# A change to a kernel

A Trainium2 kernel in Tile for eight cores. Each change is traced through the code before it is run; then its result is given, and at the end why.

## The inputs

From the reference program:

~~~python
kernel_name = 'mk_rec_standalone_d1_rec_r8_0680d7'
_drawn_inputs = setup_float32
def setup_float32(seed: int=0):
    np.random.seed(seed)
    _w = jnp.asarray
    def _rec_inputs():
        import jax
        import jax.numpy as jnp
        _rk = jax.random.key(0)
        r_x = -0.000154849 + 1.00019 * jax.random.normal(jax.random.fold_in(_rk, 1), (2048, 40, 64), jnp.float32)
        return r_x
    r_x = _rec_inputs()
    def _L0_rec_setup():
        import jax, jax.numpy as jnp
        import numpy as np
        N_FEATURE = 40
        EMBED_DIM = 64
        HIDDEN = 64
        OUT_DIM = 1
        BATCH = 256
        _ROW, _COL = np.triu_indices(N_FEATURE, k=1)
        ROW = jnp.asarray(_ROW)
        COL = jnp.asarray(_COL)
        key = jax.random.key(0)
        ks = jax.random.split(key, 7)
        s_e = 1.0 / np.sqrt(EMBED_DIM)
        s_h = 1.0 / np.sqrt(HIDDEN)
        return {'x': jax.random.normal(ks[0], (BATCH, N_FEATURE, EMBED_DIM), jnp.float32), 'W1': jax.random.uniform(ks[1], (HIDDEN, EMBED_DIM), jnp.float32, -s_e, s_e), 'b1': jax.random.uniform(ks[2], (HIDDEN,), jnp.float32, -s_e, s_e), 'W2': jax.random.uniform(ks[3], (1, HIDDEN), jnp.float32, -s_h, s_h), 'b2': jax.random.uniform(ks[4], (1,), jnp.float32, -s_h, s_h), 'Wl': jax.random.uniform(ks[5], (OUT_DIM, EMBED_DIM), jnp.float32, -s_e, s_e), 'bl': jax.random.uniform(ks[6], (OUT_DIM,), jnp.float32, -s_e, s_e)}
    _L0_rec_all = _L0_rec_setup()
    _L0_rec_in = {k: v for k, v in _L0_rec_all.items() if k in ('W1', 'b1', 'W2', 'b2', 'Wl', 'bl')}
    del _L0_rec_all
    return {'r_x': r_x, 'L0_rec_W1': _L0_rec_in['W1'], 'L0_rec_b1': _L0_rec_in['b1'], 'L0_rec_W2': _L0_rec_in['W2'], 'L0_rec_b2': _L0_rec_in['b2'], 'L0_rec_Wl': _L0_rec_in['Wl'], 'L0_rec_bl': _L0_rec_in['bl']}
def setup_float32(seed=0):
    import zlib
    import numpy as np
    out = dict(_drawn_inputs(seed))
    spreads = {}
    factors = {}
    for name, (base, spread) in spreads.items():
        noise = np.random.default_rng([zlib.crc32(name.encode()), seed]).standard_normal(out[name].shape)
        drawn = base * np.exp(spread * noise) if base else spread * noise
        out[name] = jnp.asarray(drawn.astype(out[name].dtype))
    for name, factor in factors.items():
        out[name] = (out[name] * factor).astype(out[name].dtype)
    return out
def setup_inputs():
    return {k: jnp.asarray(v).astype(jnp.bfloat16) for k, v in setup_float32(0).items()}
~~~

## The kernel

This version passes the check below.

~~~python
from concourse import mybir
from concourse.masks import make_identity
AF = mybir.ActivationFunctionType
OP = mybir.AluOpType
BF = mybir.dt.bfloat16
F32 = mybir.dt.float32
ET = mybir.EngineType
AX = mybir.AxisListType
NF, E, H, NB = 40, 64, 64, 128
BLK = 8
TILE = 24
GROUPS = (32, 32, 22)
NG = len(GROUPS)
NGB = sum(GROUPS)
PIECES = ((0, 4), (4, 8), (8, 16), (16, 24), (24, 32), (32, 40))
XI = (range(0, 4), range(28, 36), range(36, 40))
PF = range(4, 28)
NH = 14
ND, NP = 7, 5
def input_shard_spec():
    return {"r_x": (("core_a", "core_b", "hbm"), None, None)}
def _streams():
    dve, pool = [], []
    for lo, hi in ((0, 8), (8, 16), (16, 24), (24, 32), (32, 40)):
        for i in XI[0]:
            j = max(lo, i + 1)
            dve.append((i, j, hi - j))
    inner = [(i, j) for i in XI[1] for j in range(i + 1, NF)]
    first = 42
    def runs(pairs):
        out = []
        for i, j in pairs:
            if out and out[-1][0] == i and out[-1][1] + out[-1][2] == j:
                out[-1][2] += 1
            else:
                out.append([i, j, 1])
        return [tuple(r) for r in out]
    dve += runs(inner[:first])
    dve += [(i, PF.start, len(PF)) for i in XI[1]]
    dve += runs(inner[first:])
    dve += runs([(i, j) for i in XI[2] for j in range(i + 1, NF)])
    dve += [(i, PF.start, len(PF)) for i in XI[2]]
    for lo, hi in ((4, 8), (8, 16), (16, 28)):
        for i in range(PF.start, hi - 1):
            j = max(lo, i + 1)
            pool.append((i, j, hi - j))
    seen = {frozenset((i, j)) for lst in (dve, pool) for i, j0, n in lst for j in range(j0, j0 + n)}
    assert len(seen) == sum(n for lst in (dve, pool) for _, _, n in lst) == NF * (NF - 1) // 2
    return dve, pool
def _cut(pieces, most):
    out, used = [], 0
    for i, j0, n in pieces:
        while n:
            m = min(n, TILE - used % TILE)
            if m > most:
                edge = BLK - used % BLK
                m = min(m, edge if 2 * edge > BLK else edge + BLK)
            out.append((used // TILE, used % TILE, i, j0, m))
            used, j0, n = used + m, j0 + m, n - m
    return out, used
def kernel(tc, ins, outs):
    nc = tc.nc
    x, out = ins["r_x"], outs[0]
    W1, b1, W2, Wl, bl = (ins["L0_rec_" + k] for k in ("W1", "b1", "W2", "Wl", "bl"))
    with (
        tc.sbuf_pool(name="const", bufs=1) as cp,
        tc.sbuf_pool(name="pr0", bufs=ND) as prd,
        tc.sbuf_pool(name="pr1", bufs=NP) as prp,
        tc.sbuf_pool(name="hid", bufs=NH) as hp,
        tc.sbuf_pool(name="small", bufs=2) as smp,
        tc.psum_pool(name="za", bufs=2) as zap,
        tc.psum_pool(name="zd", bufs=1) as zdp,
        tc.psum_pool(name="xi", bufs=1) as xip,
        tc.psum_pool(name="lg", bufs=1) as lgp,
        tc.manual_schedule(engines={ET.PE, ET.Activation, ET.DVE, ET.Pool}),
    ):
        xs = cp.tile([128, 2, NF, E], BF, name="xs")
        xv = x[:, :, :].rearrange("(h b) i e -> b h i e", b=NB)
        w1r = cp.tile([64, 2, E], BF, name="w1r")
        wc = cp.tile([128, 3], BF, name="wc")
        def column(eng, k, v):
            for r in range(2):
                eng.dma_start(out=wc[64 * r : 64 * r + 64, k : k + 1], in_=v.rearrange("(h f) -> h f", f=1))
        blh = cp.tile([128, 1], BF, name="blh")
        nc.gpsimd.dma_start(out=w1r[:], in_=W1[:, :].rearrange("h (o e) -> h o e", o=1).to_broadcast([64, 2, E]))
        column(nc.gpsimd, 0, b1[:])
        for lo, hi in PIECES:
            nc.sync.dma_start(out=xs[:, :, lo:hi, :], in_=xv[:, :, lo:hi, :])
        column(nc.sync, 1, W2[:, :].rearrange("o h -> (o h)"))
        column(nc.sync, 2, Wl[:, :].rearrange("o h -> (o h)"))
        idn = cp.tile([128, 128], BF, name="idn")
        make_identity(nc, idn[:])
        nc.gpsimd.dma_start(out=blh[:], in_=bl[:].rearrange("(h o) -> h o", o=1).to_broadcast([128, 1]))
        idf = cp.tile([128, 128], F32, name="idf")
        warm = cp.tile([128, 128], BF, name="warm")
        nc.vector.memset(warm[:], 0.0)
        act0 = cp.tile([1, 1], F32, name="act0")
        nc.vector.memset(act0[:], 0.0)
        nc.scalar.activation(act0[:], act0[:], AF.Exp)
        w2w = cp.tile([128, 63], BF, name="w2w")
        wlw = cp.tile([128, 63], BF, name="wlw")
        w2m = cp.tile([128, 64], BF, name="w2m")
        w2b = cp.tile([128, 2], BF, name="w2b")
        wlb = cp.tile([128, 2], BF, name="wlb")
        for t in (w2w, wlw, w2m, w2b, wlb):
            nc.vector.memset(t[:], 0.0)
        wz = zap.tile([128, 2, 512], F32, name="zt", tag="zt")
        wide = warm[:, 0:1].to_broadcast([128, 512])
        def warm_up(k):
            for _ in range(k):
                nc.tensor.matmul(wz[:, 0, :], warm[:], wide, start=True, stop=True)
        warm_up(5)
        xT = cp.tile([128, NF, NB], BF, name="xT")
        w1t = cp.tile([128, H], BF, name="w1t")
        b1f = cp.tile([128, 1], F32, name="b1f")
        nb1 = cp.tile([128, 1], F32, name="nb1")
        gm = cp.tile([128, 2, NG], F32, name="gm")
        gdn = cp.tile([128, 2, 2, NG], F32, name="gdn")
        dcut, npd = _cut(_streams()[0], 11)
        pcut, npp = _cut(_streams()[1], TILE)
        assert npd % BLK == 0
        last_d = -(-npd // BLK)
        NBLK = last_d + -(-npp // BLK)
        now = [0]
        free = {"pe": 2600, "act": 1700, "dve": 800, "pool": 4100}
        LAT = 150
        INF = 10**9
        trans = [INF] * len(PIECES)
        copied = [INF] * len(PIECES)
        src = {}
        feat = [INF] * NF
        st = dict(tp=0, w=0, wdone=INF, wprep=INF, xi=0, d=0, p=0, dtime=0, z=0, zdr=None, lg=0, lgfree=INF, tail=0, zdfree=INF, lgfill=0)
        xi_ready = INF
        xi_t = [None]
        prt = {}
        pr_free = {0: [0] * ND, 1: [0] * NP}
        left = {}
        ready = []
        za = []
        za_free = [INF, INF]
        zd = None
        h = {}
        blocks = []
        lg = {}
        sm_tasks = {"pe": [], "act": [], "dve": []}
        def arrive(k):
            return 1250 + 96 * PIECES[k][1] + 1000
        def copy_piece(k, eng):
            lo, hi = PIECES[k]
            (nc.vector.tensor_copy if eng == "dve" else nc.scalar.copy)(xT[:, lo:hi, :], src[k])
            d = (67 if eng == "dve" else 107) * (hi - lo) + 60
            copied[k] = now[0] + d + LAT
            for f in range(lo, hi):
                feat[f] = copied[k]
            if k == 5:
                st["zdfree"] = copied[k]
            if k == 4:
                st["lgfree"] = copied[k]
            return d
        def transpose_piece(k):
            lo, hi = PIECES[k]
            if k == 0:
                xi_t[0] = xip.tile([128, 8, NB], BF, name="xit", tag="xi")
                v = xi_t[0][:, 0 : hi - lo, :]
            elif k % 2:
                v = zdp.tile([128, 8, NB], BF, name="zx", tag="zd")[:, 0 : hi - lo, :]
            else:
                v = lgp.tile([128, 2, 8, NB], BF, name="lgx", tag="lg")[:, 0, 0 : hi - lo, :]
            src[k] = v
            fill(v, range(lo, hi))
            d = (hi - lo) * (107 if now[0] < 4000 else 54)
            if k == 1:
                warm_up(3)
                d += 3 * 427
            trans[k] = now[0] + (hi - lo) * 107 + LAT if k < 2 else now[0] + d + LAT
            return d
        def fill(v, fs):
            for q, f in enumerate(fs):
                for r in range(2):
                    nc.tensor.transpose(v[64 * r : 64 * r + 64, q, :], xs[:, r, f, :], idn[:], tile_position=(0, 64 * r))
        def weights_pe():
            wq = zap.tile([128, 2, 512], F32, name="zt", tag="zt")
            st["wp"] = wq[:].bitcast(BF)[:, 0, 0:64]
            nc.tensor.transpose(st["wp"], w1r[:].rearrange("h k e -> h (k e)"), idn[0:64, 0:64])
            st["wdone"] = now[0] + 110 + LAT
            return 110
        def weights_act():
            nc.scalar.copy(w1t[:], st["wp"])
            st["wprep"] = now[0] + 104 + LAT
            za_free[:] = [st["wprep"], st["wprep"]]
            sm_tasks["act"].append([4700, bias_act])
            sm_tasks["dve"].append([4700, bias_dve])
            return 104
        def bias_act():
            nc.scalar.copy(b1f[:], wc[:, 0:1])
            return 53
        def bias_dve():
            nc.vector.tensor_scalar(nb1[:], wc[:, 0:1], -1.0, 0.0, OP.mult, OP.add)
            return 69
        def weights_pool():
            nc.gpsimd.tensor_copy(idf[:], idn[:])
            nc.gpsimd.tensor_copy(w2w[:, 31:32], wc[:, 1:2])
            nc.gpsimd.tensor_copy(wlw[:, 31:32], wc[:, 2:3])
            nc.gpsimd.tensor_copy(w2m[:, 32:64], wc[:, 1:2].to_broadcast([128, 32]))
            for r in range(2):
                nc.gpsimd.tensor_copy(w2b[64 * r : 64 * r + 64, r : r + 1], wc[64 * r : 64 * r + 64, 1:2])
                nc.gpsimd.tensor_copy(wlb[64 * r : 64 * r + 64, r : r + 1], wc[64 * r : 64 * r + 64, 2:3])
            return 1000
        def product(w):
            cut, key = (dcut, "d") if w == 0 else (pcut, "p")
            k, off, i, j0, m = cut[st[key]]
            if (w, k) not in prt:
                prt[w, k] = (prp if w else prd).tile([128, TILE, NB], BF, name=f"pr{w}", tag=f"pr{w}")
                pr_free[w].pop(0)
                total = npp if w else npd
                left[w, k] = min(3, -(-(total - k * TILE) // BLK))
            t = prt[w, k]
            xj = xT[:, j0 : j0 + m, :]
            if w:
                nc.gpsimd.tensor_tensor(t[:, off : off + m, :], xT[:, i : i + 1, :].to_broadcast([128, m, NB]), xj, OP.mult)
                d = 142 + 243 * m
            else:
                s = i - XI[st["xi"]].start
                nc.vector.tensor_tensor(t[:, off : off + m, :], xi_t[0][:, s : s + 1, :].to_broadcast([128, m, NB]), xj, OP.mult)
                d = 69 + 67 * m
            st[key] += 1
            total = npp if w else npd
            a, b = k * TILE + off, k * TILE + off + m
            for blk in range(a // BLK, -(-total // BLK)):
                end = min(blk * BLK + BLK, total)
                if a < end <= b:
                    ready.append((now[0] + d + LAT, w, blk, end - blk * BLK))
                elif end > b:
                    break
            return d
        def product_ready(w):
            cut, key = (dcut, "d") if w == 0 else (pcut, "p")
            if st[key] >= len(cut):
                return INF
            k, off, i, j0, m = cut[st[key]]
            t = max(feat[j0 + m - 1], feat[j0])
            if w == 0:
                if i not in XI[st["xi"]]:
                    return INF
                t = max(t, xi_ready_box[0])
            else:
                t = max(t, feat[i])
            if (w, k) not in prt:
                if not pr_free[w]:
                    return INF
                t = max(t, pr_free[w][0])
            return t
        xi_ready_box = [INF]
        def view(w, blk):
            return prt[w, blk * BLK // TILE], blk * BLK % TILE
        def z_matmuls(dst, w, blk, size, rs):
            t, b = view(w, blk)
            m = size // 2
            for c in range(2):
                for hh in range(2):
                    for r in rs:
                        p = 64 * c + 32 * hh
                        nc.tensor.matmul(
                            dst(r)[p : p + 32, : m * NB], w1t[64 * r : 64 * r + 64, 32 * hh : 32 * hh + 32],
                            t[64 * r : 64 * r + 64, b + c * m : b + c * m + m, :].rearrange("p a b -> p (a b)"),
                            start=True, stop=True, tile_position=(64 * r, p))
        def take(full):
            for q, (tt, w, blk, size) in enumerate(ready):
                if tt <= now[0] and (size == BLK or not full):
                    return ready.pop(q)
            return None
        def z_act():
            za_free.pop(0)
            _, w, blk, size = take(False)
            n = len(blocks)
            blocks.append((w, blk, size, False))
            z = zap.tile([128, 2, 512], F32, name="zt", tag="zt")
            k = 2 if st["lgfree"] > now[0] and n > BLK and n < NGB else 1
            for _ in range(k):
                z_matmuls(lambda r: z[:, r, :], w, blk, size, (0, 1))
            za.append((now[0] + 250 * k + LAT, n, z))
            return 250 * k
        def relu_act():
            TR.append(now[0])
            _, n, z = za.pop(0)
            w, blk, size, _ = blocks[n]
            m = size // 2
            ht = hp.tile([128, 2, 4, NB], BF, name="h", tag="h")
            nc.scalar.activation(ht[:, :, :m, :].rearrange("p r a b -> p r (a b)"), z[:, :, : m * NB], AF.Relu, bias=b1f[:, 0:1])
            d = 145 + 107 * size
            h[n] = [ht, now[0] + d + LAT]
            za_free.append(now[0] + d + LAT)
            return d
        def z_dve():
            if st["zdr"] is None:
                _, w, blk, size = take(True)
                st["zdr"] = [len(blocks), 0]
                blocks.append((w, blk, size, True))
            n, r = st["zdr"]
            w, blk, size, _ = blocks[n]
            z = zdp.tile([128, 512], F32, name="zd", tag="zd")
            z_matmuls(lambda r: z[:], w, blk, size, (r,))
            st["zdfree"] = INF
            st["zdz"] = (now[0] + 250 + LAT, n, r, z)
            return 250
        def relu_dve():
            _, n, r, z = st.pop("zdz")
            if r == 0:
                h[n] = [hp.tile([128, 2, 4, NB], BF, name="h", tag="h"), INF]
            hv = h[n][0][:, r].rearrange("p a b -> p (a b)")
            if n < NGB:
                nc.vector.tensor_tensor(hv, z[:], nb1[:].to_broadcast([128, 512]), OP.max)
            else:
                nc.vector.tensor_scalar(hv, z[:], b1f[:, 0:1], 0.0, OP.add, OP.max)
            d = 600
            if r == 1:
                h[n][1] = now[0] + d + LAT
                st["zdr"] = None
            else:
                st["zdr"][1] = 1
            st["zdfree"] = now[0] + d + LAT
            return d
        def relu_dve_whole():
            _, n, z = za.pop(0)
            w, blk, size, _ = blocks[n]
            blocks[n] = (w, blk, size, True)
            m = size // 2
            ht = hp.tile([128, 2, 4, NB], BF, name="h", tag="h")
            hv, zv = ht[:, :, :m, :].rearrange("p r a b -> p r (a b)"), z[:, :, : m * NB]
            if n < NGB:
                nc.vector.tensor_tensor(hv, zv, nb1[:].rearrange("p (o f) -> p o f", o=1).to_broadcast([128, 2, m * NB]), OP.max)
            else:
                nc.vector.tensor_scalar(hv, zv, b1f[:, 0:1], 0.0, OP.add, OP.max)
            d = 130 + 133 * size
            h[n] = [ht, now[0] + d + LAT]
            za_free.append(now[0] + d + LAT)
            return d
        def hid_count():
            return len(h) + len(za)
        def lg_ready():
            n = st["lg"]
            if n >= len(blocks) or n not in h:
                return INF
            if n < NGB:
                return max(h[n][1], st["lgfree"])
            return max(h[n][1], st.get("lgrfree", INF))
        def used(n):
            w, blk, size, _ = blocks[n]
            k = blk * BLK // TILE
            left[w, k] -= 1
            if left[w, k] == 0:
                pr_free[w].append(now[0] + 250 + LAT)
        def lg_block():
            n = st["lg"]
            st["lg"] += 1
            w, blk, size, dv = blocks[n]
            t, b = view(w, blk)
            ht = h.pop(n)[0]
            m = size // 2
            if n >= NGB:
                a = lgr()
                for q in range(m):
                    for r in range(2):
                        s0 = (n - NGB) * BLK + 2 * q
                        nc.tensor.matmul(a[:, r, s0 : s0 + 2], ht[:, r, q, :], w2b[:], start=True, stop=True)
                return 27 * size
            g = 0
            while n >= sum(GROUPS[: g + 1]):
                g += 1
            size_g, first = GROUPS[g], sum(GROUPS[:g])
            if n == first:
                lg[g] = lgp.tile([128, 2, 512], F32, name="lgt", tag="lg")
                lg[g, 0] = lg[g, 1] = 0
            row = size_g - 1 - lg[g, 1] if dv else lg[g, 0]
            lg[g, int(dv)] += 1
            last = n == first + size_g - 1
            nd = lg[g, 1]
            a = lg[g]
            for u in range(2):
                for v in range(2):
                    nc.tensor.matmul(
                        a[32 * v : 32 * v + 32, u, :], w2w[64 * u : 64 * u + 64, 31 - row : 63 - row],
                        ht[64 * u : 64 * u + 64, v, :, :].rearrange("p a b -> p (a b)"),
                        start=n == first, stop=last and nd == 0, tile_position=(64 * u, 32 * v))
                    nc.tensor.matmul(
                        a[64 + 32 * v : 96 + 32 * v, u, :], wlw[64 * u : 64 * u + 64, 31 - row : 63 - row],
                        t[64 * u : 64 * u + 64, b + 4 * v : b + 4 * v + 4, :].rearrange("p a b -> p (a b)"),
                        start=n == first, stop=last, tile_position=(64 * u, 64 + 32 * v))
            used(n)
            d = 250
            if last:
                if nd:
                    c0 = 32 - (size_g - nd)
                    for u in range(2):
                        for v in range(2):
                            nc.tensor.matmul(
                                a[32 * v : 32 * v + 32, u, :], w2m[64 * u : 64 * u + 64, c0 : c0 + 32],
                                wc[64 * u : 64 * u + 64, 0:1].to_broadcast([64, 512]),
                                start=False, stop=True, tile_position=(64 * u, 32 * v))
                    d += 250
                st["lgfree"] = INF
                softmax(g, now[0] + d + LAT)
            return d
        def lgr():
            if "lgr" not in lg:
                lg["lgr"] = xip.tile([128, 4, 128], F32, name="lgr", tag="xi")
            return lg["lgr"]
        def s_ready():
            n = max(st["tail"], NGB)
            st["tail"] = n
            return st.get("lgrfree", INF) if n < len(blocks) else INF
        def s_block():
            n = st["tail"]
            st["tail"] += 1
            w, blk, size, _ = blocks[n]
            t, b = view(w, blk)
            m, a = size // 2, lgr()
            for q in range(m):
                for u in range(2):
                    s0 = (n - NGB) * BLK + 2 * q + u
                    nc.tensor.matmul(a[:, 2:4, s0], t[:, b + u * m + q, :], wlb[:], start=True, stop=True)
            used(n)
            return 27 * size
        def softmax(g, t0):
            a, K = lg[g], GROUPS[g]
            ev = smp.tile([128, 2, 512], F32, name="ev", tag="ev")
            e = smp.tile([128, 2, 4, 2, 32], F32, name="e", tag="e")
            ess = [smp.tile([128, 256], F32, name=f"es{q}", tag=f"es{q}") for q in range(4)]
            s = {"n": 0}
            def evac():
                nc.scalar.copy(ev[:], a[:])
                s["tt"] = lgp.tile([128, 2, 4, 128], F32, name="tt", tag="lg")
                for uu in range(2):
                    for q in (0, 2):
                        sm_tasks["pe"].append([now[0] + 905 + LAT, transposes(uu, q)])
                return 905
            def transposes(u, q0):
                def go():
                    for q in (q0, q0 + 1):
                        nc.tensor.transpose(s["tt"][:, u, q, :], ev[:, u, 128 * q : 128 * q + 128], idf[:])
                    s["n"] += 1
                    if s["n"] == 4:
                        sm_tasks["dve"].append([now[0] + 430 + LAT, biggest])
                    return 430
                return go
            def biggest():
                lv = s["tt"][:].rearrange("p c q (w r k) -> p w r (c q) k", w=2, r=2)[:, 0, :, :, :K]
                nc.vector.tensor_reduce(gm[:, :, g : g + 1], lv, axis=AX.XY, op=OP.max, negate=True)
                d = 60 + 16 * K
                for r in range(2):
                    sm_tasks["act"].append([now[0] + d + LAT, exps(r)])
                return d
            def exps(r):
                def go():
                    lv = s["tt"][:].rearrange("p c q (w r k) -> p w r q c k", w=2, r=2)[:, 0, r, :, :, :K]
                    nc.scalar.activation(e[:, r, :, :, :K], lv, AF.Exp, bias=gm[:, r, g : g + 1], accum_out=gdn[:, 0, r, g : g + 1])
                    d = 240 + 7 * K
                    sm_tasks["dve"].append([now[0] + d + LAT, sums(r)])
                    return d
                return go
            def sums(r):
                def go():
                    sv = s["tt"][:, r].rearrange("p q (w k) -> p w q k", w=2)[:, 1]
                    if K == 32:
                        nc.vector.scalar_tensor_tensor(
                            ess[r][:].rearrange("p (q k) -> p q k", q=4), sv, blh[:, 0:1], e[:, r].rearrange("p q c k -> p q (c k)"),
                            OP.add, OP.mult, accum_out=gdn[:, 1, r, g : g + 1])
                    else:
                        ec = gn2
                        for c in range(2):
                            nc.vector.scalar_tensor_tensor(
                                ess[2 * r + c][:, 0 : 4 * K].rearrange("p (q k) -> p q k", q=4), sv[:, :, 32 * c : 32 * c + K], blh[:, 0:1],
                                e[:, r, :, c, :K], OP.add, OP.mult, accum_out=ec[:, r, c : c + 1])
                        nc.vector.tensor_tensor(gdn[:, 1, r, g : g + 1], ec[:, r, 0:1], ec[:, r, 1:2], OP.add)
                    d = 130 + 8 * K + (200 if K < 32 else 0)
                    if r == 1:
                        st["lgfree"] = now[0] + d + LAT + 400
                        if g == NG - 1:
                            sm_tasks["dve"].append([now[0] + d + 60, combine1])
                    return d
                return go
            sm_tasks["act"].append([t0, evac])
        gn2 = cp.tile([128, 2, 2], F32, name="gn2")
        mx = cp.tile([128, 2, 1], F32, name="mx")
        df = cp.tile([128, 2, NG], F32, name="df")
        wt = cp.tile([128, 2, NG], F32, name="wt")
        dn = cp.tile([128, 2, 2, NG], F32, name="dn")
        sm = cp.tile([128, 2, 2], F32, name="sm")
        def combine1():
            nc.vector.tensor_reduce(mx[:], gm[:], axis=AX.X, op=OP.min)
            nc.vector.tensor_tensor(df[:], mx[:].to_broadcast([128, 2, NG]), gm[:], OP.subtract)
            sm_tasks["act"].append([now[0] + 300 + LAT, combine2])
            return 300
        def combine2():
            nc.scalar.activation(wt[:], df[:], AF.Exp)
            sm_tasks["dve"].append([now[0] + 200 + LAT, combine3])
            return 100
        def combine3():
            for q in range(2):
                nc.vector.tensor_tensor(dn[:, q], wt[:], gdn[:, q], OP.mult)
            nc.vector.tensor_reduce(sm[:].rearrange("p a (b o) -> p a b o", o=1), dn[:], axis=AX.X, op=OP.add)
            return 400
        def due(lst):
            return next((q for q, s in enumerate(lst) if s[0] <= now[0]), None)
        def soon(lst, d):
            return any(now[0] < s[0] <= now[0] + d for s in lst)
        def new_zd(nready):
            if st["zdfree"] <= now[0] and st["zdr"] is None and hid_count() < NH - 1 and nready >= 2 and len(blocks) < NBLK - 2:
                if any(q[0] <= now[0] and q[3] == BLK for q in ready):
                    return z_dve()
            return None
        def pick_pe():
            t = now[0]
            if not st["w"] and st["tp"] >= 1 and t >= 3150 and (st["tp"] >= 2 or t > 3400):
                st["w"] = 1
                return weights_pe()
            if st["tp"] < 1 and arrive(0) > t:
                return None
            nready = sum(1 for q in ready if q[0] <= t)
            urgent = len(za) == 0
            if urgent and za_free and za_free[0] <= t and nready and hid_count() < NH - 1:
                return z_act()
            if st["zdr"] is not None and st["zdr"][1] == 1 and st["zdfree"] <= t:
                return z_dve()
            q = due(sm_tasks["pe"])
            if q is not None and not urgent:
                return sm_tasks["pe"].pop(q)[1]()
            if not urgent:
                d = new_zd(nready)
                if d:
                    return d
            if za_free and za_free[0] <= t and nready and hid_count() < NH - 1:
                return z_act()
            k = st["tp"]
            if k < len(PIECES) and arrive(k) <= t:
                ok = copied[k - 2] if k >= 3 else 0
                if ok <= t:
                    st["tp"] += 1
                    d = transpose_piece(k)
                    if k == 0:
                        xi_ready_box[0] = t + d + LAT
                    return d
            d = new_zd(nready)
            if d:
                return d
            q = due(sm_tasks["pe"])
            if q is not None:
                return sm_tasks["pe"].pop(q)[1]()
            if lg_ready() <= t:
                return lg_block()
            if s_ready() <= t:
                return s_block()
            if st["xi"] < len(XI) - 1 and st["d"] < len(dcut) and dcut[st["d"]][2] not in XI[st["xi"]]:
                if st["dtime"] <= t:
                    st["xi"] += 1
                    xi_t[0] = xip.tile([128, 8, NB], BF, name="xit", tag="xi")
                    fs = XI[st["xi"]]
                    fill(xi_t[0][:, 0 : len(fs), :], fs)
                    xi_ready_box[0] = t + 54 * len(fs) + LAT
                    return 54 * len(fs)
            return None
        def pick_copy(eng):
            for k in range(len(PIECES)):
                if copied[k] == INF and trans[k] <= now[0]:
                    return copy_piece(k, eng)
            return None
        def pick_act():
            if st["w"] == 1 and st["wdone"] <= now[0]:
                st["w"] = 2
                return weights_act()
            q = due(sm_tasks["act"])
            if q is not None:
                return sm_tasks["act"].pop(q)[1]()
            if soon(sm_tasks["act"], 200):
                return None
            if za and za[0][0] <= now[0]:
                return relu_act()
            return pick_copy("act")
        def pick_dve():
            t = now[0]
            can_p = product_ready(0) <= t
            if not (can_p and len(ready) < 2):
                d = pick_copy("dve")
                if d:
                    return d
            q = due(sm_tasks["dve"])
            if q is not None:
                return sm_tasks["dve"].pop(q)[1]()
            can_r = "zdz" in st and st["zdz"][0] <= t
            if can_r and not (can_p and len(ready) < 3):
                return relu_dve()
            if st["d"] == len(dcut) and za and za[0][0] <= t and free["act"] > t + 250:
                return relu_dve_whole()
            if soon(sm_tasks["dve"], 300) and len(ready) > 4:
                return None
            if can_p and not ("zdz" in st and st["zdz"][0] <= t + (400 if len(ready) > 8 else 150) and len(ready) > 4):
                d = product(0)
                st["dtime"] = t + d + LAT
                if st["d"] == len(dcut):
                    st["lgrfree"] = t + d + LAT
                return d
            return None
        def pick_pool():
            if st["p"] == 3 and "idf" not in st:
                if now[0] < 6400:
                    return None
                st["idf"] = 1
                return weights_pool()
            return product(1) if product_ready(1) <= now[0] else None
        TR = []
        picks = (("pe", pick_pe), ("act", pick_act), ("dve", pick_dve), ("pool", pick_pool))
        while st["lg"] < NBLK or st["tail"] < NBLK or any(sm_tasks.values()):
            for eng, pick in picks:
                if free[eng] <= now[0]:
                    d = pick()
                    if d:
                        free[eng] = now[0] + d
            now[0] += 10
            assert now[0] < 200000, (st, za_free, len(blocks), hid_count(), sm_tasks)
        print("MODEL", now[0], len(TR), st["dtime"], [q[4] for q in dcut])
        a, n = lg["lgr"], NF * (NF - 1) // 2 - NGB * BLK
        tm = smp.tile([128, 2, 1], F32, name="tm")
        nc.vector.tensor_reduce(tm[:], a[:, 0:2, :n], axis=AX.X, op=OP.max, negate=True)
        nm = smp.tile([128, 2, 1], F32, name="nm")
        nc.vector.tensor_tensor(nm[:], tm[:], mx[:], OP.min)
        dm = smp.tile([128, 2, 1], F32, name="dm")
        nc.vector.tensor_tensor(dm[:], nm[:], mx[:], OP.subtract)
        e = smp.tile([128, 2, 128], F32, name="e2", tag="e2")
        es = smp.tile([128, 2, 128], F32, name="es2", tag="es2")
        td = smp.tile([128, 2, 2], F32, name="td")
        wl = smp.tile([128, 2], F32, name="wl")
        td2 = smp.tile([128, 2, 2], F32, name="td2")
        for r in range(2):
            nc.scalar.activation(e[:, r, :n], a[:, r, :n], AF.Exp, bias=nm[:, r, :], accum_out=td[:, 0, r : r + 1])
            if r == 0:
                nc.scalar.activation(wl[:], dm[:].rearrange("p r o -> p (r o)"), AF.Exp)
        nc.vector.scalar_tensor_tensor(es[:, 0, :n], a[:, 2, :n], blh[:, 0:1], e[:, 0, :n], OP.add, OP.mult, accum_out=td[:, 1, 0:1])
        nc.vector.tensor_tensor(td2[:], sm[:], wl[:].rearrange("p (o r) -> p o r", o=1).to_broadcast([128, 2, 2]), OP.mult)
        nc.vector.scalar_tensor_tensor(es[:, 1, :n], a[:, 3, :n], blh[:, 0:1], e[:, 1, :n], OP.add, OP.mult, accum_out=td[:, 1, 1:2])
        ts = smp.tile([128, 2, 2], F32, name="ts")
        nc.vector.tensor_tensor(ts[:], td[:], td2[:], OP.add)
        yb = smp.tile([128, 2], BF, name="yb")
        rc = smp.tile([128, 2], F32, name="rc")
        nc.vector.reciprocal(rc[:], ts[:, 0])
        nc.vector.tensor_tensor(yb[:], ts[:, 1], rc[:], OP.mult)
        yp = lgp.tile([2, 128], BF, name="yp", tag="lg")
        nc.tensor.transpose(yp[:], yb[:], idn[:])
        mine = smp.tile([2, 128], BF, name="mine")
        nc.vector.tensor_copy(mine[:], yp[:])
        every = smp.tile([2, 8, 128], BF, name="every")
        with tc.collective(replica_groups=[list(range(8))], shared_outs=[every[:]], sems=1) as cc:
            (recv,) = cc.sems
            inc = cc.remote_dma_broadcast_einops(every[:], mine[:], remote_sem=recv, repeat="R p f -> S p R f")
            cc.wait_inc(recv, inc, acquire=[every[:]])
        nc.sync.dma_start(out=out[:, :].rearrange("(r p f) o -> p r (f o)", r=8, p=2), in_=every[:])
~~~

## The check

Each version is built for the chip and then run in the instruction-level simulator with its race detector on. The run must end, and the outputs must be finite and agree with the reference within bounds. A version can fail by a data race, a semaphore race, a deadlock, NaN or inf, wrong values, a read of memory that it has not written, or a refusal by the build. The simulator fills memory that was never written with NaN and refuses most reads of bytes that still belong to an earlier tile. Tile gives a tile its slot at its first write; tiles of one tag take their slots in the order in which the code first writes them, while other ready work may be reordered; a deadlock over slots is found when the kernel is built. The race detector takes semaphore waits and drains, with what follows from them, as order. Queue order serves between TensorE's matmuls and transposes, except in the row-tile case below; on another engine it does not order a compute instruction's write after an earlier compute instruction's read, whatever the distance. It also counts as data races, when nothing orders them, two engines on one PSUM bank and 32-partition quadrant, reads included; two matmuls from different row tiles of one tiling mode into one bank and quadrant; and two Pool instructions in which different Q7 cores both read or both write the same 16 partitions, the cores being counted from each operand's start partition. A wait on an engine's compute instruction covers its earlier compute instructions. Most reads of SBUF or PSUM bytes last written under another tensor's name are refused, padding included.

## Change 1, to the kernel above

~~~diff
--- before.py
+++ after.py
@@ -168,12 +168,11 @@
                 v = lgp.tile([128, 2, 8, NB], BF, name="lgx", tag="lg")[:, 0, 0 : hi - lo, :]
             src[k] = v
             fill(v, range(lo, hi))
-            d = (hi - lo) * (107 if now[0] < 4000 else 54)
+            trans[k] = whole((hi - lo) * (107 if now[0] < 4000 else 54), 64) + LAT
             if k == 1:
                 warm_up(3)
-                d += 3 * 427
-            trans[k] = now[0] + (hi - lo) * 107 + LAT if k < 2 else now[0] + d + LAT
-            return d
+                whole(3 * 427, 64)
+            return 10
         def fill(v, fs):
             for q, f in enumerate(fs):
                 for r in range(2):
@@ -182,8 +181,8 @@
             wq = zap.tile([128, 2, 512], F32, name="zt", tag="zt")
             st["wp"] = wq[:].bitcast(BF)[:, 0, 0:64]
             nc.tensor.transpose(st["wp"], w1r[:].rearrange("h k e -> h (k e)"), idn[0:64, 0:64])
-            st["wdone"] = now[0] + 110 + LAT
-            return 110
+            st["wdone"] = whole(110, 64) + LAT
+            return 10
         def weights_act():
             nc.scalar.copy(w1t[:], st["wp"])
             st["wprep"] = now[0] + 104 + LAT
@@ -253,12 +252,31 @@
         xi_ready_box = [INF]
         def view(w, blk):
             return prt[w, blk * BLK // TILE], blk * BLK % TILE
+        rt = [0, 0]
+        ZT = 240
+        def whole(d, k):
+            t = max(now[0], *rt) + (0 if st.get("mode", k) == k else 108)
+            st["mode"] = k
+            rt[:] = [t + d, t + d]
+            return t + d
+        def halves(k=1):
+            t = now[0] + (0 if st.get("mode", 32) == 32 else 108)
+            st["mode"] = 32
+            order = (0, 1) if rt[0] <= rt[1] else (1, 0)
+            for r in order:
+                rt[r] = max(t, rt[r]) + k * ZT
+            return order, max(rt)
+        def half(r):
+            t = now[0] + (0 if st.get("mode", 32) == 32 else 108)
+            st["mode"] = 32
+            rt[r] = max(t, rt[r]) + ZT
+            return rt[r]
         def z_matmuls(dst, w, blk, size, rs):
             t, b = view(w, blk)
             m = size // 2
-            for c in range(2):
-                for hh in range(2):
-                    for r in rs:
+            for r in rs:
+                for c in range(2):
+                    for hh in range(2):
                         p = 64 * c + 32 * hh
                         nc.tensor.matmul(
                             dst(r)[p : p + 32, : m * NB], w1t[64 * r : 64 * r + 64, 32 * hh : 32 * hh + 32],
@@ -276,10 +294,11 @@
             blocks.append((w, blk, size, False))
             z = zap.tile([128, 2, 512], F32, name="zt", tag="zt")
             k = 2 if st["lgfree"] > now[0] and n > BLK and n < NGB else 1
+            order, end = halves(k)
             for _ in range(k):
-                z_matmuls(lambda r: z[:, r, :], w, blk, size, (0, 1))
-            za.append((now[0] + 250 * k + LAT, n, z))
-            return 250 * k
+                z_matmuls(lambda r: z[:, r, :], w, blk, size, order)
+            za.append((end + LAT, n, z))
+            return 10
         def relu_act():
             TR.append(now[0])
             _, n, z = za.pop(0)
@@ -301,8 +320,8 @@
             z = zdp.tile([128, 512], F32, name="zd", tag="zd")
             z_matmuls(lambda r: z[:], w, blk, size, (r,))
             st["zdfree"] = INF
-            st["zdz"] = (now[0] + 250 + LAT, n, r, z)
-            return 250
+            st["zdz"] = (half(r) + LAT, n, r, z)
+            return 10
         def relu_dve():
             _, n, r, z = st.pop("zdz")
             if r == 0:
@@ -344,12 +363,13 @@
             if n < NGB:
                 return max(h[n][1], st["lgfree"])
             return max(h[n][1], st.get("lgrfree", INF))
-        def used(n):
+        h_end = [0]
+        def used(n, end):
             w, blk, size, _ = blocks[n]
             k = blk * BLK // TILE
             left[w, k] -= 1
             if left[w, k] == 0:
-                pr_free[w].append(now[0] + 250 + LAT)
+                pr_free[w].append(end + LAT)
         def lg_block():
             n = st["lg"]
             st["lg"] += 1
@@ -363,7 +383,8 @@
                     for r in range(2):
                         s0 = (n - NGB) * BLK + 2 * q
                         nc.tensor.matmul(a[:, r, s0 : s0 + 2], ht[:, r, q, :], w2b[:], start=True, stop=True)
-                return 27 * size
+                h_end[0] = whole(27 * size, 128)
+                return 10
             g = 0
             while n >= sum(GROUPS[: g + 1]):
                 g += 1
@@ -376,7 +397,8 @@
             last = n == first + size_g - 1
             nd = lg[g, 1]
             a = lg[g]
-            for u in range(2):
+            order, end = halves()
+            for u in order:
                 for v in range(2):
                     nc.tensor.matmul(
                         a[32 * v : 32 * v + 32, u, :], w2w[64 * u : 64 * u + 64, 31 - row : 63 - row],
@@ -386,21 +408,20 @@
                         a[64 + 32 * v : 96 + 32 * v, u, :], wlw[64 * u : 64 * u + 64, 31 - row : 63 - row],
                         t[64 * u : 64 * u + 64, b + 4 * v : b + 4 * v + 4, :].rearrange("p a b -> p (a b)"),
                         start=n == first, stop=last, tile_position=(64 * u, 64 + 32 * v))
-            used(n)
-            d = 250
+            used(n, end)
             if last:
                 if nd:
                     c0 = 32 - (size_g - nd)
-                    for u in range(2):
+                    order, end = halves()
+                    for u in order:
                         for v in range(2):
                             nc.tensor.matmul(
                                 a[32 * v : 32 * v + 32, u, :], w2m[64 * u : 64 * u + 64, c0 : c0 + 32],
                                 wc[64 * u : 64 * u + 64, 0:1].to_broadcast([64, 512]),
                                 start=False, stop=True, tile_position=(64 * u, 32 * v))
-                    d += 250
                 st["lgfree"] = INF
-                softmax(g, now[0] + d + LAT)
-            return d
+                softmax(g, end + LAT)
+            return 10
         def lgr():
             if "lgr" not in lg:
                 lg["lgr"] = xip.tile([128, 4, 128], F32, name="lgr", tag="xi")
@@ -419,8 +440,9 @@
                 for u in range(2):
                     s0 = (n - NGB) * BLK + 2 * q + u
                     nc.tensor.matmul(a[:, 2:4, s0], t[:, b + u * m + q, :], wlb[:], start=True, stop=True)
-            used(n)
-            return 27 * size
+            end = whole(27 * size, 128)
+            used(n, end)
+            return 10
         def softmax(g, t0):
             a, K = lg[g], GROUPS[g]
             ev = smp.tile([128, 2, 512], F32, name="ev", tag="ev")
@@ -439,9 +461,10 @@
                     for q in (q0, q0 + 1):
                         nc.tensor.transpose(s["tt"][:, u, q, :], ev[:, u, 128 * q : 128 * q + 128], idf[:])
                     s["n"] += 1
+                    end = whole(430, 128)
                     if s["n"] == 4:
-                        sm_tasks["dve"].append([now[0] + 430 + LAT, biggest])
-                    return 430
+                        sm_tasks["dve"].append([end + LAT, biggest])
+                    return 10
                 return go
             def biggest():
                 lv = s["tt"][:].rearrange("p c q (w r k) -> p w r (c q) k", w=2, r=2)[:, 0, :, :, :K]
@@ -514,7 +537,7 @@
             if not st["w"] and st["tp"] >= 1 and t >= 3150 and (st["tp"] >= 2 or t > 3400):
                 st["w"] = 1
                 return weights_pe()
-            if st["tp"] < 1 and arrive(0) > t:
+            if st["tp"] < 1 and arrive(0) > t or min(rt) > t:
                 return None
             nready = sum(1 for q in ready if q[0] <= t)
             urgent = len(za) == 0
@@ -538,7 +561,7 @@
                     st["tp"] += 1
                     d = transpose_piece(k)
                     if k == 0:
-                        xi_ready_box[0] = t + d + LAT
+                        xi_ready_box[0] = trans[0]
                     return d
             d = new_zd(nready)
             if d:
@@ -556,8 +579,8 @@
                     xi_t[0] = xip.tile([128, 8, NB], BF, name="xit", tag="xi")
                     fs = XI[st["xi"]]
                     fill(xi_t[0][:, 0 : len(fs), :], fs)
-                    xi_ready_box[0] = t + 54 * len(fs) + LAT
-                    return 54 * len(fs)
+                    xi_ready_box[0] = whole(54 * len(fs), 64) + LAT
+                    return 10
             return None
         def pick_copy(eng):
             for k in range(len(PIECES)):
~~~

### Trace

1. Hunks in order.
 - `transpose_piece`: `trans[k]` comes from `whole(...)` and it returns 10. Tags xi, zd, lg, with the same transposes and three warm-ups into `wz`.
 - `weights_pe`: `wdone` from `whole`. Tag zt.
 - New `rt`, `whole`, `halves`, `half`. `z_matmuls` puts `r` outermost.
 - `z_act`: clock and row order; `z_dve`: clock. Tags zt, zd.
 - `used(n, end)`, `lg_block`, `s_block`: clock, and row order `u in order`. Tags lg, xi.
 - `transposes.go`: `end` from `whole`.
 - `pick_pe`: gate `min(rt) > t`; `xi_ready_box` set from `trans[0]` and, at the refill, from `whole`.
 No shape, pool or operand changes. What changes is the emission order and the order of row tiles.

2. Names. `whole`, `halves` and `half` are closures defined after `transpose_piece` but before the `while` loop that calls anything, so they are bound. `rt[:] =` and `rt[r] =` mutate a list, so no rebinding is needed. `used` has two callers, and both pass `end`. In `lg_block`, `order, end` is assigned before `used(n, end)`, and the tail branch returns before that with `h_end[0]`. No name is unbound.

3. Does putting `r` outermost, or order (1, 0), bring two row tiles into one bank and quadrant? In `z_act`, `dst(r)` is `z[:, r, :]`, 512 fp32, exactly one 2 KiB bank: row tile 0 writes bank 0 and row tile 64 writes bank 1. The Trainium skill's PSUM page bars different row tiles only from the same bank. With k = 2 the order is r0, r1, r0, r1 or r1, r0, r1, r0, and each bank still sees one row tile. In `lg_block`, `a[..., u, :]` likewise ties row tile u to bank u, and the `w2m` correction uses the same u. Banks: zt 4, zd 1, xi 1, lg 2, eight in all, so live tiles share none.

4. `z_dve` sends both row tiles into the one zd bank, one per call. `st["zdfree"] = INF` holds off the next `z_dve` until `relu_dve` is emitted. The new zd tile must then wait for that relu, which waited for the matmuls before it. The semaphore chain orders the two row tiles.

5. Accumulation flags under order (1, 0). `start=n==first` clears a bank by quadrants. w2w matmuls cover quadrants 0 and 1 and wlw matmuls quadrants 2 and 3, each once per (u, v). Every bank and quadrant has one opening matmul, whichever u is first. The w2m matmul comes after all of them with `start=False`. Sums are unaffected.

6. First trips by hand. `arrive(0)` = 2634, so piece 0 goes at 2640: rt = 3068, trans[0] = 3218. At 3070 piece 1 (arrive 3018): trans[1] = 3498 + 150 = 3648, warm-ups to 4779. At 3150 weights, ahead of the gate: end 4889, wdone 5039. PE order is piece 1, warm-ups, weights.

7. Could the first z tile take `wz`'s slot before the later warm-ups, a slot cycle? The first block needs `(0, 1, 7)`, which reads feature 7, so piece 1 is already copied. `za_free` is INF until `weights_act` at about 5040. The three warm-ups are always emitted earlier, which rules out the cycle.

8. Can `lg_block` read `w2w` before `weights_pool` fills column 31, giving zeros? ACT copies piece 0 at 3220 and DVE copies piece 1 at 3650, copied at 4128. Pool runs (4,5,3), (5,6,2), (6,7,1) at 871, 628 and 385, ending near 6015, then holds at `st["p"] == 3` until 6400. `lgfree` needs piece 4 copied. Piece 2 goes at 4890, trans 5472. The first z at about 5300 has priority with a 108 mode switch, then piece 3 ends near 6220. Piece 4 follows, then its transposes 432, latency 150 and copy 596 or more, so `lgfree` is past 7200. The 6400 emission comes first, by some 800.

9. Transpose slots: `ok = copied[k - 2] if k >= 3` guards zd and lg reuse. `zdfree` and `lgfree` open only when pieces 5 and 4 are copied. The xi refill requires every product of the old range emitted (`dcut[st["d"]][2] not in XI[...]` and `dtime <= t`), and lgr waits for `lgrfree`. Each new first write is emitted after the old tile's readers.

10. `hid`: `z_act` and a new zd both need `hid_count() < 13`. At most 13 in h and za plus one pending zd block make 14 = NH. Tag zt: `za_free` gains an entry only when a relu is emitted. `pr`: a slot returns in `used`, after the block's lg or s matmuls. A tail zd block may have its r = 1 matmuls still to come when `s_block` frees its tile. Those matmuls depend on a DVE relu and on products already made, not on the new product, and `s_block` waits for `lgrfree`, set only once every DVE product is emitted, so a cycle is unlikely.

11. Can the loop stall until the 200000 assertion? `halves` adds 240 to both clocks and `half` alternates r, so `min(rt)` always falls behind `t` again. The priorities of picks are otherwise unchanged, and idle PE falls through to the xi refill. The lower-priority work is reached when ready blocks run out.

12. Middle and last: the sole short block. DVE has 150 + 60 + 192 + 6 + 96 = 504 products, 63 blocks; Pool has 276, so 34 blocks and one of size 4. If that one fell at n < 86, `lg_block` would read four unwritten rows of the pr tile. Pool needs 276·243 plus about 48·142, roughly 74 us from 4.1 us, plus 1 us of weights: ready near 80 us. `take` is first in, first out, so n < 86 would need more than 11 DVE blocks unmade at 80 us. DVE products take about 39 us in all and are preferred while `ready` is short. The cheaper PE clock makes blocks pass sooner, pushing n up. This is an estimate, not a full run, but the margin is wide.

13. Groups: rows come from the counters `lg[g, 0]` and `lg[g, 1]`, so a different ACT/DVE split still gives distinct rows, and c0 follows `nd`. Softmax tasks are appended as before, with `s["n"] == 4` after all sixteen transposes (four calls of two, over two u).

14. Weighing: no certain fault. The riskiest new access is the row-outermost matmuls, closed by `z[:, r, :]` and `a[..., u, :]` giving each row tile its own bank. Residual risk lies in the rescheduled order, mainly the short block's place in step 12. The forecast is that this version passes.

Verdict before the run: it passes the check (chance of passing: 84 in 100).

### Result

The version read memory that it had not written, or went out of bounds.

~~~text
concourse.bass_interp.WorkerFailure: Worker process crashed during simulation: 1 (exit code 1), 2 (exit code 1), 3 (exit code 1), 4 (exit code 1), 5 (exit code 1), 6 (exit code 1), 7 (exit code 1), 8 (exit code 1)
Worker 1 raised RuntimeError: Attempt to read data for psum tensor lgr_2404 (id: 136) accessed memory that's potentially conflicting with
- xit_1900 (line 579, id: 105)
(The other workers' errors are in this exception's `raised`, and on stderr.)
~~~

## Trying a fix

The refused read is of lgr_2404; xit_1900, from line 579, owns the conflicting bytes. Both have tag xi. A four-feature xit covers bytes 0 to 1023, the planes `a[:, 0:2]`. The final read takes n = 780 - 86*8 = 92 columns, but both `lg_block` and `s_block` start a block at `(n - NGB) * BLK`. With 98 blocks, twelve lie in the tail: eleven of 8 and one of 4. They fill 0 to 91 only if the short one is last. The new clock in `whole` and `halves` reorders blocks, so the short one likely came earlier from 86 on, leaving four columns unwritten and using 92 to 95. Step 12 checked only n < 86. The repair must give packed, matching columns in both places; summing sizes does so without altering the new schedule.

~~~diff
--- before.py
+++ after.py
@@ -382,5 +382,5 @@
                 for q in range(m):
                     for r in range(2):
-                        s0 = (n - NGB) * BLK + 2 * q
+                        s0 = sum(v[2] for v in blocks[NGB:n]) + 2 * q
                         nc.tensor.matmul(a[:, r, s0 : s0 + 2], ht[:, r, q, :], w2b[:], start=True, stop=True)
                 h_end[0] = whole(27 * size, 128)
@@ -439,5 +439,5 @@
             for q in range(m):
                 for u in range(2):
-                    s0 = (n - NGB) * BLK + 2 * q + u
+                    s0 = sum(v[2] for v in blocks[NGB:n]) + 2 * q + u
                     nc.tensor.matmul(a[:, 2:4, s0], t[:, b + u * m + q, :], wlb[:], start=True, stop=True)
             end = whole(27 * size, 128)
~~~

All tail blocks before n are already in `blocks`, so the sum is fixed whenever either function runs. The twelve sizes add to 92, and logits and values of one product get the same column wherever the short block stands. No clock, slot or emission order moves. A short block at n < 86 would still break, but it would have left no gap in columns 0 to 91. A second fault hidden behind the read remains the main risk. Chance of passing: 88 in 100.

The patched version passed the check.

The pass confirms that packed columns remove the refused read and that values agree with the reference. The old and new column formulas differ only for a block that follows the short one in the tail, so the short block stood at one of the indices 86 to 96. Each place was not tested alone, the exact index remains unprinted, and the patched version was not run on a chip. It cures the fault and gives up none of the change. A separate guard is still missing, which would not have cured this fault: nothing asserts that all blocks below `NGB` are full.

## Why change 1 failed

The deciding rule is the check's: most reads of bytes last written under another tensor's name are refused, those of the final reductions included, so every column that the final reductions read must have been written under `lgr`. Before the change only timing protected these lines. `take(False)` accepts a block of any size, and under the old PE clock the short one came last, at index 97. A chip is harmed too (not run): by the code, four columns of leftover bf16 data enter the softmax and four pairs at columns 92 to 95 drop out.

The trace in hindsight. Step 12 went wrong. It found the size-4 block but asked only whether it "fell at n < 86", taking any tail place as harmless. No step put `s0 = (n - NGB) * BLK + 2 * q` beside `a[:, 0:2, :n]`. Step 12's own estimate, the short block in the tail but not shown last, called for that sum. Its claim that the cheaper PE clock was "pushing n up" is also false: the kernel before the change could pass only with the short block last, and under the new clock it came earlier. Step 9's "Each new first write is emitted after the old tile's readers" covers slot order, not which columns of `lgr` get written.

Three smaller slips: step 11 says `halves` adds 240, but it adds `k*ZT`, 480 for k = 2; step 12 calls `take` first in, first out, but it passes over entries that are not yet due, and `take(True)` passes over the short block; step 13 counts sixteen transposes where four calls of two make eight. Step 12's possible fault below 86 did not show in the patched version, which passed, though no line of it rules that out.

To carry over. When a change to a modelled clock can reorder blocks of unequal size, check every index of the form block number times full size against the reader's extent, with the short block in each place the queue allows, not only in the last.
